# A change to a kernel

A Trainium2 kernel in raw Bass. Each change is traced through the code before it is run; then its result is given, and at the end why.

## The inputs

The reference program's inputs, by name, type and shape:

~~~text
x: float32 [4, 1024, 512]
ctx_1024: float32 [4, 1601, 512]
mask_1x1xSxS2_ik0: int32 [1, 1, 1024, 1601]
L0_attn_k: float32 [1, 2048, 512]
L0_attn_v: float32 [1, 2048, 512]
L0_attn_scale_factor: float32 [1]
L0_attn_dropout_p: float32 [1]
L0_xattn_Wq_w: float32 [512, 512]
L0_xattn_Wq_b: float32 [512]
L0_xattn_Wk_w: float32 [512, 512]
L0_xattn_Wk_b: float32 [512]
L0_xattn_Wv_w: float32 [512, 512]
L0_xattn_Wv_b: float32 [512]
L0_xattn_Wo_w: float32 [512, 512]
L0_xattn_Wo_b: float32 [512]
L0_ffn_w_shared_in: float32 [512, 1024]
L0_ffn_w_shared_out: float32 [512, 512]
L0_ffn_w1_shared: float32 [512, 1024]
L0_ffn_w2: float32 [8, 512, 512]
L0_ffn_w_gate: float32 [512, 8]
L0_ffn_gate_bias: float32 [8]
~~~

## The kernel

This version passes the check below. Parts that the changes do not touch are left out, as marked.

~~~python
import concourse.bass as bass
from concourse import mybir
from concourse.alu_op_type import AluOpType as ALU
from contextlib import ExitStack
import itertools
import numpy as np
F32 = mybir.dt.float32
F32R = mybir.dt.float32r
BF16 = mybir.dt.bfloat16
I32 = mybir.dt.int32
U32 = mybir.dt.uint32
ACT = mybir.ActivationFunctionType
# ... lines 13 to 15 left out
B, S, D = 4, 1024, 512
TOK = B * S
DC = D // P
T1 = 2048
T1C = T1 // P
# ... lines 21 to 23 left out
BANK = 512
# ... lines 25 to 33 left out
def allocator(ctx, nc, tag):
    def sb(name, shape, dt=F32):
        return ctx.enter_context(nc.sbuf_tensor(f"{tag}_{name}", shape, dt))
    def ps(name, shape, dt=F32):
        return ctx.enter_context(nc.psum_tensor(f"{tag}_{name}", shape, dt))
    def sem(name):
        return nc.alloc_semaphore(f"{tag}_{name}")
    return sb, ps, sem
def clear_semaphores(nc, earlier):
    nc.clear_and_free_semaphores(nc.allocated_since(earlier))
    nc.all_engine_barrier()
def make_identity(nc, ident, ident_b):
    with ExitStack() as ctx:
        _, _, sem = allocator(ctx, nc, "id")
        made = sem("made")
        with nc.Block() as block:
            @block.gpsimd
            def _(pool):
                pool.memset(ident[:, :], 0.0).then_inc(made, 1)
                pool.wait_ge(made, 1)
                pool.affine_select(out=ident[:, :], in_=ident[:, :], compare_op=ALU.not_equal,
                                   fill=1.0, base=0, pattern=[[-1, P]], channel_multiplier=1).then_inc(made, 1)
                pool.wait_ge(made, 2)
                pool.tensor_copy(ident_b[:, :], ident[:, :]).then_inc(made, 1)
def tokens(ap):
    return ap.rearrange("(t p) n -> t p n", p=P)
def one(ap, i):
    return ap[ds(i, 1)].squeeze(0)
def self_attention(nc, ident, x, k, v, x1, opening, weights, context):
    NB = T1 // BANK
    KB = BANK // P
    tiles = TOK // P
    SPREAD = B
    rows_of_scale = x.rearrange("b (j r) n -> b j r n", j=NB)[:, :, 0, :]
    k_t, v_t = tokens(k[0]), tokens(v[0])
    x_t, x1_t = tokens(x.rearrange("b s n -> (b s) n")), tokens(x1)
    with ExitStack() as ctx:
        sb, ps, sem = allocator(ctx, nc, "sa")
        kT = opening.keys
        vs = [sb(f"v_{part}", [P, T1C, D], F32R) for part in ("high", "low")]
        scale = sb("scale", [P, B, NB, D])
        x_norm, x_add = sb("x_norm", [P, D]), sb("x_add", [P, D])
        normed = sb("normed", [P, D])
        nT = [sb(f"nT_{part}", [P, DC, P], F32R) for part in ("high", "low")]
        scaled, prob = [opening.rows[:, n, :, :] for n in range(2)]
        pT = [sb(f"pT_{part}", [P, T1C, P], F32R) for part in ("high", "low")]
        out = sb("out", [P, D])
        stats, mean_var, var, rstd, power = sb("stats", [P, 6]), sb("mean_var", [P, 2]), sb("var", [P, 1]), sb("rstd", [P, 1]), sb("power", [P, 1])
# ... lines 82 to 88 stand in the diff
        last_ps = [scores[:, n, :].rearrange("p (c n) -> p c n", n=P) for n in range(NB)]
        nT_ps = ps("nT_ps", [P, DC, P])
# ... lines 91 to 97 stand in the diff
        weights_in, rows_in = [sem(f"weights_in{i}") for i in range(len(weights))], sem("rows_in")
        next_rows_in = sem("next_rows_in")
        last_turned, last_high, last_low = sem("last_turned"), sem("last_high"), sem("last_low")
        scale_stat, scale_root, scale_ready = sem("scale_stat"), sem("scale_root"), sem("scale_ready")
        norm_in = sem("norm_in")
        add_in = sem("add_in")
        stored = sem("stored")
        constant = sem("constant")
        stat = sem("stat")
        root = sem("root")
        normal = sem("normal")
        turned = sem("turned")
        nT_high, nT_low = sem("nT_high"), sem("nT_low")
        scored = sem("scored")
        scaled_to = sem("scaled_to")
        peak = sem("peak")
        exped = sem("exped")
        p_turned = sem("p_turned")
        pT_high, pT_low = sem("pT_high"), sem("pT_low")
        weighed = sem("weighed")
# ... lines 118 to 127 stand in the diff
            if n < GROUPS_W:
                return scale[:, n // DC, n % DC, :]
            return opening.rows[:, 0, n - GROUPS_W, :]
        def last_target(part, n):
            if n < GROUPS_W:
                return opening.weights[n // DC][part][:, :, n % DC * P:(n % DC + 1) * P]
            r = n - GROUPS_W
            return opening.cT[part][:, :, r * P:(r + 1) * P]
        with nc.Block() as block:
            @block.sync
            def _(sp):
                def load_norm(t):
                    sp.wait_ge(normal, t + 2)
                    sp.dma_start(x_norm[:, :], one(x_t, t)).then_inc(norm_in, 16)
                def load_add(t):
                    sp.wait_ge(summed, t + 2)
                    sp.dma_start(x_add[:, :], one(x_t, t)).then_inc(add_in, 16)
                def store(t):
# ... lines 146 to 172 stand in the diff
                    load_norm(t + 3)
                    load_add(t + 1)
                    store(t + 1)
                sp.wait_ge(scaled_to, NB * (tiles - S // P) + NB + 1)
                for w, weight in enumerate(weights):
                    sp.dma_start(scale[:, w, :, :], weight.rearrange("(r p) n -> p r n", p=P)).then_inc(weights_in[w], 16)
                for t in (tiles - 2, tiles - 1):
                    load_add(t)
                    if t == tiles - 1:
                        sp.wait_ge(exped, tiles + 2)
                        sp.dma_start(opening.rows[:, 0, 0:FULL, :],
                                     context[0][0:FULL * P, :].rearrange("(r p) n -> p r n", p=P)).then_inc(rows_in, 16)
                        sp.wait_ge(p_turned, NB * tiles + NB + 1)
                        sp.dma_start(opening.rows[:, 1, 0:FULL, :],
                                     context[0][FULL * P:2 * FULL * P, :].rearrange("(r p) n -> p r n", p=P)).then_inc(next_rows_in, 16)
                    store(t)
                sp.wait_ge(next_rows_in, 16)
                sp.wait_ge(stored, 16 * (tiles + 2))
            @block.gpsimd
            def _(pool):
                pool.sem_inc(root, 2)
                pool.memset(power[:, :], -0.5).then_inc(constant, 1)
                pool.wait_ge(constant, 1)
                pool.memset(scale_power[:, :], -0.5).then_inc(constant, 1)
                pool.wait_ge(constant, 2)
                def step(t):
                    pool.wait_ge(stat, t + 1)
                    pool.tensor_tensor(rstd[:, :], var[:, :], power[:, :], ALU.pow).then_inc(root, 1)
                def scale_step(b):
                    pool.wait_ge(scale_stat, b + 1)
                    pool.tensor_tensor(scale_rstd[:, :], scale_var[:, :], scale_power[:, :], ALU.pow).then_inc(scale_root, 1)
# ... lines 204 to 210 stand in the diff
                for b in range(1, B):
                    step(b + 1)
                    scale_step(b)
                with pool.Fori(0, tiles - B - 1) as t:
                    step(t + B + 1)
            @block.tensor
            def _(pe):
                def turn(t):
                    pe.wait_ge(normal, t + 3)
                    pe.wait_ge(nT_low, t)
                    for dc in range(DC):
                        last = pe.transpose(nT_ps[:, dc, :], normed[:, dc * P:(dc + 1) * P], ident[:, :])
                    last.then_inc(turned, 1)
                def turn_k(i):
                    wait_raw(pe, i)
                    if i >= len(k_ps):
                        pe.wait_ge(k_low, i - len(k_ps) + 1)
                    for dc in range(DC):
                        last = pe.transpose(k_ps[i % len(k_ps)][:, dc, :], raw[i % RAWS][:, dc * P:(dc + 1) * P], ident[:, :])
                    last.then_inc(k_turned, 1)
                def score(t, j):
                    if j == 0:
                        pe.wait_ge(nT_low, t + 1)
                    pe.wait_ge(scaled_to, NB * (t - 1) + j + 2 + NB)
                    for dc in range(DC):
                        last = matmul3(pe, scores[:, j, :], [n[:, dc, :] for n in nT],
                                       [kt[:, dc, j * BANK:(j + 1) * BANK] for kt in kT], dc == 0, dc == DC - 1)
                    last.then_inc(scored, 1)
                def turn_p(t, j):
                    if j == 0:
                        pe.wait_ge(exped, t + 3)
                    pe.wait_ge(pT_low, NB * t + j + 2)
                    for n in range(KB):
                        last = pe.transpose(pT_ps[j % 2][:, n, :], prob[:, j, n * P:(n + 1) * P], ident[:, :])
                    last.then_inc(p_turned, 1)
                def weigh(t, j):
                    if j == 0:
                        pe.wait_ge(summed, t + 2)
                    if isinstance(t, int) and t == 0 and j == 0:
                        wait_v_split(pe)
                    pe.wait_ge(pT_low, NB * t + j + 4)
                    for n in range(j * KB, (j + 1) * KB):
                        last = matmul3(pe, o_ps[:, :], [p[:, n, :] for p in pT], [w[:, n, :] for w in vs],
                                       n == 0, n == T1C - 1)
                    if j == NB - 1:
                        last.then_inc(weighed, 1)
                def turn_last(n):
                    if n == 0:
                        pe.wait_ge(scaled_to, NB * tiles + NB + 1)
                    if n < GROUPS_W and n % DC == 0:
                        pe.wait_ge(weights_in[n // DC], 16)
                    if n == GROUPS_W:
                        pe.wait_ge(rows_in, 16)
                    if n >= NB:
                        pe.wait_ge(last_low, n - NB + 1)
                    for dc in range(DC):
                        last = pe.transpose(last_ps[n % NB][:, dc, :], last_source(n)[:, dc * P:(dc + 1) * P], ident[:, :])
                    last.then_inc(last_turned, 1)
                def tile(t, ahead):
                    if ahead >= 1:
                        for j in range(NB - 1):
                            score(t + 1, j)
                    turn_p(t, 0)
                    turn_p(t, 1)
                    if ahead >= 1:
                        score(t + 1, NB - 1)
                    if ahead >= 2:
                        turn(t + 2)
                    for j in range(NB):
                        weigh(t, j)
                        if j + 2 < NB:
                            turn_p(t, j + 2)
                        for n in range(FULL) if ahead == 0 else ():
                            turn_last(FULL * j + n)
                    for n in range(FULL * NB, LAST_GROUPS) if ahead == 0 else ():
                        turn_last(n)
# ... lines 287 to 301 stand in the diff
                    tile(t + 1, 2)
                tile(tiles - 2, 1)
                tile(tiles - 1, 0)
            @block.scalar
            def _(act):
                def high_n(t):
                    act.wait_ge(turned, t + 3)
                    act.activation(nT[0][:, :, :], nT_ps[:, :, :], ACT.Copy).then_inc(nT_high, 1)
                def exp(t):
                    act.wait_ge(p_turned, NB * t + 1 + NB)
                    act.wait_ge(peak, t + 3)
                    act.activation(prob[:, :, :], scaled[:, :, :], ACT.Exp, bias=neg_max[:, 0:1],
                                   accum_out=total[:, 0:1]).then_inc(exped, 1)
                def high_p(t, j):
                    if j == 0:
                        act.wait_ge(weighed, t + 2)
                    act.wait_ge(p_turned, NB * t + j + 2 + NB)
                    act.activation(pT[0][:, j * KB:(j + 1) * KB, :], pT_ps[j % 2][:, :, :], ACT.Copy).then_inc(pT_high, 1)
                def high_last(n):
                    act.wait_ge(last_turned, n + 1)
                    act.activation(last_target(0, n), last_ps[n % NB], ACT.Copy).then_inc(last_high, 1)
                def tile(t, ahead):
                    high_p(t, 0)
                    high_p(t, 1)
                    if ahead >= 2:
                        high_n(t + 2)
                    for j in (2, 3):
                        high_p(t, j)
                        for n in range(FULL) if ahead == 0 else ():
                            high_last(FULL * (j - 2) + n)
                    for n in range(2 * FULL, LAST_GROUPS) if ahead == 0 else ():
                        high_last(n)
                    if ahead >= 1:
                        exp(t + 1)
                def high_k(i):
                    act.wait_ge(k_turned, i + 1)
                    act.activation(kT[0][:, :, i * P:(i + 1) * P], k_ps[i % len(k_ps)], ACT.Copy).then_inc(k_high, 1)
                def high_v(i):
                    wait_raw(act, T1C + i)
                    act.activation(vs[0][:, i, :], raw[(T1C + i) % RAWS], ACT.Copy).then_inc(v_high, 1)
                act.sem_inc(exped, 2)
                for i in range(T1C):
                    high_k(i)
                    if i == KB - 1:
# ... lines 346 to 355 stand in the diff
                tile(tiles - 1, 0)
            @block.vector
            def _(dve):
                def normalize(t):
                    dve.wait_ge(norm_in, 16 * (t + 1))
                    dve.wait_ge(root, t + 2)
                    dve.bn_stats(stats[:, :], x_norm[:, :])
                    dve.drain()
                    dve.bn_aggr(mean_var[:, :], stats[:, :])
                    dve.drain()
                    dve.tensor_scalar_add(var[:, :], mean_var[:, 1:2], EPS).then_inc(stat, 1)
                    dve.wait_ge(turned, t + 2)
                    dve.wait_ge(root, t + 3)
                    dve.tensor_scalar(normed[:, :], x_norm[:, :], mean_var[:, 0:1], rstd[:, 0:1],
                                      ALU.subtract, ALU.mult).then_inc(normal, 1)
                def low_n(t):
                    dve.wait_ge(nT_high, t + 1)
                    dve.tensor_tensor(nT[1][:, :, :], nT_ps[:, :, :], words(nT[0][:, :, :]), ALU.subtract).then_inc(nT_low, 1)
                def scale_block(t, j):
                    if j == 0:
                        dve.wait_ge(exped, t + 2)
                    dve.wait_ge(scored, NB * t + j + 1)
                    batch = scale[:, ds(t // (S // P), 1), j, :].squeeze(1)
                    if isinstance(t, int) and t == 0:
                        dve.wait_ge(scale_ready, 1)
                    dve.tensor_tensor(scaled[:, j, :], scores[:, j, :], batch, ALU.mult).then_inc(scaled_to, 1)
                def row_max(t):
                    dve.wait_ge(scaled_to, NB * (t + 1) + 1 + NB)
                    dve.tensor_reduce(neg_max[:, 0:1], scaled[:, :, :], AX.XY, ALU.max, negate=True).then_inc(peak, 1)
                def low_p(t, j):
                    dve.wait_ge(pT_high, NB * t + j + 1)
                    dve.tensor_tensor(pT[1][:, j * KB:(j + 1) * KB, :], pT_ps[j % 2][:, :, :],
                                      words(pT[0][:, j * KB:(j + 1) * KB, :]), ALU.subtract).then_inc(pT_low, 1)
                def invert(t):
                    dve.wait_ge(summed, t + 2)
                    dve.wait_ge(exped, t + 3)
                    dve.reciprocal(inv_total[:, :], total[:, :]).then_inc(inverse, 1)
                def add(t):
                    dve.wait_ge(weighed, t + 3)
                    dve.wait_ge(inverse, t + 1)
                    dve.wait_ge(add_in, 16 * (t + 1))
                    dve.wait_ge(stored, 16 * (t + 2))
                    dve.scalar_tensor_tensor(out[:, :], o_ps[:, :], inv_total[:, 0:1], x_add[:, :],
                                             ALU.mult, ALU.add).then_inc(summed, 1)
                def low_k(i):
                    dve.wait_ge(k_high, i + 1)
                    dve.tensor_tensor(kT[1][:, :, i * P:(i + 1) * P], k_ps[i % len(k_ps)],
                                      words(kT[0][:, :, i * P:(i + 1) * P]), ALU.subtract).then_inc(k_low, 1)
                def low_v(i):
                    dve.wait_ge(v_high, i + 1)
                    dve.tensor_tensor(vs[1][:, i, :], raw[(T1C + i) % RAWS], words(vs[0][:, i, :]),
                                      ALU.subtract).then_inc(v_low, 1)
                def scale_group(b, j):
                    if j == 0:
                        dve.wait_ge(scale_in[b], 16)
                    dve.bn_stats(scale_stats[:, j, :], scale[:, b, j, :])
# ... lines 412 to 418 left out
                def scale_normal(b, j):
                    dve.wait_ge(scale_root, b + 1)
                    last = dve.tensor_scalar(scale[:, b, j, :], scale[:, b, j, :], scale_mean_var[:, j, 0:1],
                                             scale_rstd[:, j:j + 1], ALU.subtract, ALU.mult)
                    if j == NB - 1:
                        last.then_inc(scale_ready, 1)
                        dve.wait_ge(scale_ready, b + 1)
                def low_last(n):
                    dve.wait_ge(last_high, n + 1)
                    dve.tensor_tensor(last_target(1, n), last_ps[n % NB], words(last_target(0, n)),
                                      ALU.subtract).then_inc(last_low, 1)
                def next_scales(t, j):
                    if isinstance(t, int) and 0 < t < B:
                        scale_normal(t, j)
                    if isinstance(t, int) and t + 1 < B:
                        scale_group(t + 1, j)
                def tile(t, ahead):
                    invert(t)
                    if ahead >= 2:
                        normalize(t + 2)
                    if ahead >= 1:
                        for j in range(NB - 1):
                            scale_block(t + 1, j)
                            next_scales(t, j)
                    low_p(t, 0)
                    low_p(t, 1)
                    if ahead >= 1:
                        scale_block(t + 1, NB - 1)
                        row_max(t + 1)
                    if ahead >= 2:
                        low_n(t + 2)
                    next_scales(t, NB - 1)
                    for j in (2, 3):
                        low_p(t, j)
                        for n in range(FULL) if ahead == 0 else ():
                            low_last(FULL * (j - 2) + n)
                    for n in range(2 * FULL, NB * FULL - FULL) if ahead == 0 else ():
                        low_last(n)
                    add(t)
                    for n in range(NB * FULL - FULL, LAST_GROUPS) if ahead == 0 else ():
                        low_last(n)
                dve.sem_inc(normal, 2)
                dve.sem_inc(scaled_to, NB + 1)
                dve.sem_inc(peak, 2)
                dve.sem_inc(pT_low, 3)
                dve.sem_inc(summed, 2)
                normalize(0)
# ... lines 466 to 491 stand in the diff
                with dve.Fori(0, tiles - 2 - B) as t:
                    tile(t + B, 2)
                tile(tiles - 2, 1)
                tile(tiles - 1, 0)
BLOCKS = 4
FULL = 3
TILES = [FULL] * (BLOCKS - 1) + [FULL + 1]
TILES_B = sum(TILES)
KEYS = [FULL * P] * (BLOCKS - 1) + [S2 - (BLOCKS - 1) * FULL * P]
MASKED = -1e9
QT = S // P
KT = (S2 + P - 1) // P
LAST = S2 - (KT - 1) * P
assert TILES_B == KT
WIDE = max(KEYS) + 1
class Opening:
    def __init__(self, nc, late, early):
        self.queries = late.enter_context(nc.sbuf_tensor("queries", [P, 2, GH, S], F32R, side="right"))
        weights = early.enter_context(nc.sbuf_tensor("weights", [P, 4, DC, D], F32R, side="right"))
        self.rows = early.enter_context(nc.sbuf_tensor("rows", [P, 2, 4, D], F32, side="right"))
        self.keys = [weights[:, :, :, :].rearrange("p w c n -> p (w c n)").rearrange("p (c n) -> p c n", n=T1),
                     self.queries[:, :, :, :].rearrange("p h j n -> p (h j n)").rearrange("p (c n) -> p c n", n=T1)]
        self.first, self.second = self.queries[:, 0, :, :], self.queries[:, 1, :, :]
        halves = self.second.rearrange("p j n -> p (j n)").rearrange("p (h c n) -> p h c n", h=2, n=D)
        self.wq = [halves[:, part, :, :] for part in range(2)]
        self.wk, self.wv = [[weights[:, 2 * w + part, :, :] for part in range(2)] for w in range(2)]
        self.weights = [self.wk, self.wv, self.wq]
        flat = self.first.rearrange("p j n -> p (j n)")
        size = DC * WIDE
        self.cT = [flat[:, part * size:(part + 1) * size].rearrange("p (c n) -> p c n", n=WIDE) for part in range(2)]
class MaskPreparation:
    ROUNDS = [(0, 8), (8, KT)]
    def __init__(self, sb, ps, sem, ident_b, mask, mask_q, mask_t, any_key):
        self.rows = mask[0, 0].rearrange("(t p) n -> t p n", p=P)
        self.ident_b, self.mask_q, self.mask_t, self.any_key = ident_b, mask_q, mask_t, any_key
        self.raw, self.zero, self.tile = sb("mk_raw", [P, S2], I32), sb("mk_zero", [P, S2], BF16), sb("mk_tile", [P, S2], BF16)
        self.none, self.some, self.weight = sb("mk_none", [P, 1]), sb("mk_some", [P, 1]), sb("mk_weight", [P, 1])
        self.some_b = sb("mk_some_b", [P, P], BF16)
        self.turned_ps, self.some_ps = ps("mk_turned_ps", [P, 8, P], BF16), ps("mk_some_ps", [P, BANK])
        self.raw_in, self.zeroed = sem("mk_raw_in"), sem("mk_zeroed")
        self.weighted, self.turned = sem("mk_weighted"), sem("mk_turned")
        self.copied, self.kept = sem("mk_copied"), sem("mk_kept")
    def load(self, sp, t):
        source = one(self.rows, t)
        sp.wait_ge(self.zeroed, t + 2)
        sp.dma_start(self.raw[:, :], source).then_inc(self.raw_in, 16)
    def vector(self, dve, t):
        dve.wait_ge(self.raw_in, 16 * (t + 1))
        dve.tensor_scalar(self.zero[:, :], self.raw[:, :], 0.0, None, ALU.is_equal).then_inc(self.zeroed, 1)
# ... lines 541 to 573 left out
def context_keys_values(nc, ident, ident_b, context, opening, bk, bv, mask, masks, kT_out, v_out, x1, q_rows):
    steps = B * BLOCKS
    wk, wv, rows = opening.wk, opening.wv, opening.rows
    with ExitStack() as ctx:
        sb, ps, sem = allocator(ctx, nc, "cxl")
# ... lines 579 to 614 left out
        def loops(eng, body):
# ... lines 616 to 620 left out
            with eng.Fori(0, B - 1) as b:
                batch(b, False)
            batch(B - 1, True)
        with nc.Block() as block:
            @block.sync
            def _(sp):
# ... lines 627 to 659 left out
                sp.wait_ge(v_stored, 16 * (TILES_B * B + 2))
# ... lines 661 to 671 left out
            def _(pe):
                def turn(b, q, r):
                    if r == 0:
                        pe.wait_ge(rows_in[q % 2], 16 * rows_arrived(b, q))
                    pe.wait_ge(cT_low, before(b, q) + max(r - 1, 0) + 3)
                    n = size(q, r)
                    for dc in range(DC):
                        last = pe.transpose(banks[:, r % 2, dc * n:(dc + 1) * n],
                                            rows[0:n, q % 2, r, dc * P:(dc + 1) * P], ident[0:n, 0:n])
                    last.then_inc(turned, 1)
                def keys(b, q, following):
                    s = BLOCKS * b + q
                    for hd in range(DC):
                        if following and hd < TILES[following[1]]:
                            turn(*following, hd)
# ... lines 687 to 722 left out
           banks[:, r % 2, 0:DC * n].rearrange("p (c n) -> p c n", c=DC), ACT.Copy).then_inc(cT_high, 1)
# ... lines 724 to 750 left out
            words(cT[q % 2][0][:, :, first:first + n]), ALU.subtract).then_inc(cT_low, 1)
                def low_k(b, q, following):
                    s = BLOCKS * b + q
                    for hd in range(DC):
                        if following and hd < TILES[following[1]]:
                            low_c(*following, hd)
                        dve.wait_ge(k_high, 4 * s + hd + 1)
                        dve.scalar_tensor_tensor(
                 kT[1][:, hd, 0:KEYS[q]], outs[:, hd, 0:KEYS[q]], k_bias[:, hd:hd + 1],
                 words(kT[0][:, hd, 0:KEYS[q]]), ALU.add, ALU.subtract).then_inc(k_low, 1)
# ... lines 761 to 770 left out
                def normalize_queries(s):
                    norm.normalize(dve, q_rows[s], q_rows[s], s).then_inc(normed, 1)
# ... lines 773 to 775 left out
                def body(b, q, following):
                    low_k(b, q, following(1))
# ... lines 778 to 785 left out
class LayerNorm:
# ... lines 787 to 807 left out
    def normalize(self, dve, out, rows, s):
        dve.wait_ge(self.root, s + 3)
        for r in range(self.R):
            last = dve.tensor_scalar(out[:, r, :], rows[:, r, :], self.mean_var[:, r, 0:1], self.rstd[:, r:r + 1],
                                     ALU.subtract, ALU.mult)
        return last
# ... lines 814 to 842 left out
def maximum_of_slot(dve, scores, mask_q, half, slot, unread, maxima):
    j_qt, kb, qt = slot // MB, slot % MB, slot // MB % QB
    return dve.tensor_tensor_reduce(
        out=unread[slot % 2][:, :], in0=scores[:, 0:MKEYS],
        in1=mask_q[:, half * QB + qt, MFIRST[kb]:MFIRST[kb] + MKEYS], scale=1.0, scalar=LOWEST,
# ... lines 848 to 857 left out
class FirstOutputs:
    def __init__(self, late, nc, first, queries_1, mask_q_flat):
        self.rows = late.enter_context(nc.sbuf_tensor("first_rows", [P, QB, D], F32, side="right"))
# ... lines 861 to 866 left out
        raw = mask_q_flat[:, :].bitcast(F32)
        raw = [raw[:, n * size:(n + 1) * size].rearrange("p (c n) -> p c n", n=D) for n in range(3)]
        self.wo_rows, self.o_in, self.next_o_in = raw
# ... lines 870 to 875 left out
def project_queries(nc, ident, x1, wq, bq, any_key, qT_out, rows, first, kT, qT, v, mask_q, row):
# ... lines 877 to 886 left out
    with ExitStack() as ctx:
        sb, ps, sem = allocator(ctx, nc, "pql")
# ... lines 889 to 899 left out
        high_n, low_n = sem("high_n"), sem("low_n")
# ... lines 901 to 907 left out
        with nc.Block() as block:
            @block.sync
            def _(sp):
# ... lines 911 to 936 left out
                for st in stored:
                    sp.wait_ge(st, 16 * 2 * B)
# ... lines 939 to 954 left out
            def _(pe):
                def turn(s, r):
                    n = R * s + r
                    if s >= 2:
                        pe.wait_ge(normal, s - 1)
                    if n >= 2:
                        pe.wait_ge(low_n, n - 1)
                    for dc in range(DC):
                        last = pe.transpose(banks[:, r % 2, dc, :], rows[s % 2][:, r, dc * P:(dc + 1) * P], ident[:, :])
                    last.then_inc(turned, 1)
# ... lines 965 to 981 left out
                for r in range(R):
                    turn(0, r)
                for s in range(steps):
                    pe.wait_ge(low_n, R * (s + 1))
                    for hd in range(DC):
# ... lines 987 to 991 left out
                        if s + 1 < steps:
                            turn(s + 1, hd)
# ... lines 994 to 999 left out
            def _(act):
                def high(s, r):
# ... lines 1002 to 1004 left out
                    act.activation(nT[s % 2][0][:, :, r * P:(r + 1) * P], banks[:, r % 2, :, :], ACT.Copy).then_inc(high_n, 1)
# ... lines 1006 to 1019 left out
            def _(dve):
# ... lines 1021 to 1023 left out
                def normalize(s):
                    norm.normalize(dve, rows[s % 2], rows[s % 2], s - 2).then_inc(normal, 1)
                def low(s, r):
                    dve.wait_ge(high_n, R * s + r + 1)
# ... lines 1028 to 1045 left out
                for s in range(steps):
                    for hd in range(DC):
# ... lines 1048 to 1056 left out
                        if hd == 2 and s + 2 < steps:
                            normalize(s + 2)
# ... lines 1059 to 1065 left out
def cross_attention(nc, ident, ident_b, kT, qT, v, mask_q, mask_t, row, oT, first, queries_1, probs, any_key, outputs, Wo, bo, x1):
    HALF = S // BANK
    units = B * GROUPS * HALF
# ... lines 1069 to 1077 left out
    SCALE = float(1.0 / np.sqrt(np.float32(DK)))
    with ExitStack() as ctx:
        sb, ps, sem = allocator(ctx, nc, "xa")
# ... lines 1081 to 1119 left out
        def wait_added(eng, u, kt, own):
# ... lines 1121 to 1124 left out
            if kt in own["dve"]:
                eng.wait_ge(dve_added, PAIRS * (DVE_ADDS * u + own["dve"].index(kt) + 1) + 1 + PAIRS * DVE_ADDS)
            else:
                eng.wait_ge(pool_added, PAIRS * (POOL_ADDS * u + max(own["pool"].index(kt), 1)) + 1 + PAIRS * POOL_ADDS)
        def loops(eng, unit):
# ... lines 1130 to 1132 left out
            with eng.Fori(0, units // (2 * HALF) - 1) as it:
                four(it * (2 * HALF), False)
            four(units - 2 * HALF, True)
        def later_loops(eng, unit, last_unit):
# ... lines 1137 to 1140 left out
            with eng.Fori(0, units // four - 1) as it:
# ... lines 1142 to 1146 left out
        with nc.Block() as block:
# ... lines 1148 to 1323 left out
            def _(act):
# ... lines 1325 to 1339 left out
                def exp(u, kt, ring, own):
                    n, keys = KT * u + kt, keys_of(kt)
                    act.wait_ge(weighed, n - RING + 2 + RING)
                    wait_added(act, u, kt - RING, own)
                    for pr in range(PAIRS):
                        act.wait_ge(scored, PAIRS * n + pr + 1)
                        act.activation(prob[ring][pr][0:keys, :, :], scores[pr][0:keys, :, :], ACT.Exp,
                                       scale=SCALE).then_inc(exped, 1)
                def unit(u, par, half, at, more):
                    for kt in range(KT):
                        if kt + 1 < KT:
                            exp(u, kt + 1, (at + kt + 1) % RING, OWN if more else OWN_LAST)
                        elif more:
                            exp(u + 1, 0, (at + KT) % RING, OWN)
# ... lines 1354 to 1368 left out
                exp(0, 0, 0, OWN)
# ... lines 1370 to 1487 left out
class TileTables:
# ... lines 1489 to 1501 left out
    def fill(self, nc, dve, h, next_row, first_row):
# ... lines 1503 to 1517 left out
        source = self.whole
        for n in range(3):
            skip, target = 1 << n, ends[n % 2]
            dve.tensor_copy(target[:, 0:skip], source[:, 0:skip])
            dve.tensor_tensor(target[:, skip:E], source[:, skip:E], source[:, 0:E - skip], ALU.add)
            dve.drain()
            source = target
        dve.tensor_tensor(self.shift[:, :], source[:, :], self.whole[:, :], ALU.subtract)
        dve.tensor_scalar(self.step[:, :], self.whole[:, :], -float(P), float(REGION[h]), ALU.mult, ALU.add)
        dve.tensor_tensor(past, number.unsqueeze(2).broadcast_to(shape), each_tile(source[:, :]), ALU.is_ge)
# ... lines 1528 to 1548 left out
def hidden_layers(nc, ident, oT, outputs, x1, w_in, w_gate, gate_bias, x2, hT, sorted_in, plan, w_out, ws):
# ... lines 1550 to 1557 left out
    with ExitStack() as keep:
# ... lines 1559 to 1572 left out
        with ExitStack() as ctx:
# ... lines 1574 to 1583 left out
            raw = [g_raw[:, :, :], raw_t, two_chunks(hidden[:, :, :]), two_chunks(rows2[:, :, :]), raw_t]
            raw += [late_raw[:, :, :]] * DC
# ... lines 1586 to 1596 left out
            before, ones_b, behind = sb("before", [P, P], BF16), sb("ones_b", [P, P], BF16), sb("behind", [P, 1])
# ... lines 1598 to 1611 left out
            high_n, low_n = sem("high_n"), sem("low_n")
# ... lines 1613 to 1627 left out
            with nc.Block() as block:
                @block.sync
                def _(sp):
# ... lines 1631 to 1661 left out
                    def load_piece(n):
# ... lines 1663 to 1666 left out
                        sp.dma_start(raw[n], pieces[n][0]).then_inc(w_loaded[n], 16)
# ... lines 1668 to 1728 left out
                def _(pe):
# ... lines 1730 to 1737 left out
                    def turn(s, r):
                        pe.wait_ge(normal, s + 3)
                        if s:
                            pe.wait_ge(low_n, R * s + r + 2)
                        for dc in range(DC):
                            last = pe.transpose(turned_of(s, r)[:, dc, :], rows2[:, r, dc * P:(dc + 1) * P], ident[:, :])
                        last.then_inc(turned, 1)
# ... lines 1745 to 1778 left out
                    def body(s, half, more):
                        for r in range(R) if more else ():
                            project(s + 1, r)
                            if s == 0 and r == 1:
                                for turn_r in range(R):
                                    turn(0, turn_r)
# ... lines 1785 to 1791 left out
                        for n in range(R, NH):
                            if more:
                                turn(s + 1, n - R)
# ... lines 1795 to 1800 left out
                def _(act):
# ... lines 1802 to 1805 left out
                    def split_n(s, half, r):
                        act.wait_ge(turned, R * s + r + 1)
                        act.activation(nT[half][0][:, :, r * P:(r + 1) * P], turned_of(s, r), ACT.Copy).then_inc(high_n, 1)
                    def high_piece(n):
                        act.wait_ge(w_loaded[n], 16)
                        act.activation(pieces[n][1], raw[n], ACT.Copy).then_inc(w_high, 1)
# ... lines 1812 to 1843 left out
                def _(dve):
# ... lines 1845 to 1859 left out
                    def normalize(s):
                        if s:
                            dve.wait_ge(turned, R * s)
                        norm.normalize(dve, rows2, rows, s).then_inc(normal, 1)
                    def low_piece(n):
                        dve.wait_ge(w_high, n + 1)
                        dve.tensor_tensor(pieces[n][2], raw[n], words(pieces[n][1]), ALU.subtract).then_inc(w_low, 1)
                    def start():
                        statistics(0)
                        normalize(0)
# ... lines 1870 to 1885 left out
                        normalize(1)
                        low_piece(4)
                    def split_n(s, half, r):
                        dve.wait_ge(high_n, R * s + r + 1)
# ... lines 1890 to 1955 left out
                    def body(s, half, more):
                        if s == 0:
                            start()
                        elif more:
# ... lines 1960 to 1962 left out
                            normalize(s + 1)
# ... lines 1964 to 1993 left out
def experts(nc, ident, hT, x2, shared, sorted_in, sorted_out, ws, w2, plan, y):
    tiles = TOK // P
    FIRST = PART_TILES[0]
# ... lines 1997 to 2004 left out
    with ExitStack() as ctx:
        sb, ps, sem = allocator(ctx, nc, "ex")
# ... lines 2007 to 2031 left out
        def through(eng, first, count, body):
            whole = count // RING
            with eng.Fori(0, whole) as n:
# ... lines 2035 to 2044 left out
        with nc.Block() as block:
            @block.sync
            def _(sp):
# ... lines 2048 to 2059 left out
                def load_sum(t):
# ... lines 2061 to 2064 left out
                    source = shared_t if t < FIRST else x_t
                    sp.dma_start(sums[t % SUMS], one(source, t)).then_inc(sum_in[t % SUMS], 16)
# ... lines 2067 to 2079 left out
                through(sp, ROUTED, ROUTED_TILES[0], lambda i, slot, turn: load_routed(0, i, slot))
# ... lines 2081 to 2119 left out
            def _(pe):
                def turn_rows(g, slot, turn):
                    pe.wait_ge(src_in[slot], 16 * (turn + 1))
# ... lines 2123 to 2139 left out
                def routed(part, count):
                    first = STARTS[part]
                    def body(i, slot, turn):
                        turn_rows(first + i + 1, (slot + 1) % RING, turn + (slot + 1) // RING)
# ... lines 2144 to 2164 left out
            def _(act):
# ... lines 2166 to 2181 left out
                def keep(part, i, slot, turn):
                    n = STARTS[part] - ROUTED + i
                    place = one(tokens(sorted_out[part]), i)
                    act.wait_ge(rows_out[slot], 16 * (turn - ROUTED // RING + 1))
# ... lines 2186 to 2189 left out
                def routed(part, count):
                    def body(i, slot, turn):
                        high_routed(STARTS[part] - ROUTED + i + 1, (slot + 1) % RING)
                        keep(part, i, slot, turn)
# ... lines 2194 to 2213 left out
            def _(dve):
# ... lines 2215 to 2256 left out
                through(dve, ROUTED, ROUTED_TILES[0], lambda i, slot, turn: low_routed(ROUTED + i, slot))
# ... lines 2258 to 2271 left out
def decoder_layer(nc, x, context, mask, k, v, Wq, bq, Wk, bk, Wv, bv, Wo, bo, w_shared_in, w_shared_out, w1, w2,
# ... lines 2273 to 2276 left out
    kT = [dram(f"kT_{part}", [B, D, S2]) for part in ("high", "low")]
    qT = [dram(f"qT_{part}", [B, D, S]) for part in ("high", "low")]
    values = dram("values", [B, GROUPS, S2, P])
    row = dram("row", [H, P])
    oT = dram("oT", [B * GROUPS, P, S])
# ... lines 2282 to 2286 left out
    with ExitStack() as ctx:
# ... lines 2288 to 2296 left out
        with ExitStack() as masks:
            mask_q_flat = masks.enter_context(nc.sbuf_tensor("mask_q", [P, QT * S2], BF16))
# ... lines 2299 to 2326 left out
def kernel(**inputs):
# ... lines 2328 to 2338 left out
    return result.results[0]["out_y"].reshape(B, S, D)
~~~

## The check

Each version is built for the chip and then run in the instruction-level simulator with its race detector on. The run must end, and the outputs must be finite and agree with the reference within bounds. A version can fail by a data race, a semaphore race, a deadlock, NaN or inf, wrong values, a read of memory that it has not written, or a refusal by the build. The simulator fills memory that was never written with NaN and refuses most reads of bytes that still belong to an earlier tile. The race detector takes semaphore waits and drains, with what follows from them, as order. Queue order serves between TensorE's matmuls and transposes, except in the row-tile case below; on another engine it does not order a compute instruction's write after an earlier compute instruction's read, whatever the distance. It also counts as data races, when nothing orders them, two engines on one PSUM bank and 32-partition quadrant, reads included; two matmuls from different row tiles of one tiling mode into one bank and quadrant; and two Pool instructions in which different Q7 cores both read or both write the same 16 partitions, the cores being counted from each operand's start partition. A wait on an engine's compute instruction covers its earlier compute instructions. Most reads of SBUF or PSUM bytes last written under another tensor's name are refused, padding included.

## Change 1, to the kernel above

~~~diff
--- before.py
+++ after.py
@@ -82,7 +82,11 @@
         neg_max, total, inv_total = sb("neg_max", [P, 1]), sb("total", [P, 1]), sb("inv_total", [P, 1])
         spare = sb("spare", [P, D])
         raw = [prob[:, j, :] for j in range(NB)] + [out[:, :], x_add[:, :], spare[:, :]]
+        raw += [scale[:, b, j, :] for b in range(B - 1, 0, -1) for j in range(NB)]
         RAWS = len(raw)
+        ARRIVALS = 10
+        POOL_V = T1C // 2
+        IN_PROB, IN_SCALE = RAWS + NB - T1C, RAWS - T1C
         scale_stats, scale_mean_var = sb("scale_stats", [P, NB, 6]), sb("scale_mean_var", [P, NB, 2])
         scale_var, scale_rstd, scale_power = sb("scale_var", [P, NB]), sb("scale_rstd", [P, NB]), sb("scale_power", [P, NB])
         scores = ps("scores", [P, NB, BANK])
@@ -91,7 +95,7 @@
         pT_ps = [ps(f"pT_ps{i}", [P, KB, P]) for i in range(2)]
         o_ps = ps("o_ps", [P, D])
         k_ps = [pT_ps[0][:, :, :], pT_ps[1][:, :, :], o_ps[:, :].rearrange("p (c n) -> p c n", n=P)]
-        raw_in = [sem(f"raw_in{i}") for i in range(RAWS)]
+        raw_in = [sem(f"raw_in{i}") for i in range(ARRIVALS)]
         k_turned, k_high, k_low = sem("k_turned"), sem("k_high"), sem("k_low")
         v_high, v_low, v_low_pool = sem("v_high"), sem("v_low"), sem("v_low_pool")
         scale_in = [sem(f"scale_in{b}") for b in range(B)]
@@ -118,10 +122,10 @@
         inverse = sem("inverse")
         summed = sem("summed")
         def wait_raw(eng, m):
-            eng.wait_ge(raw_in[m % RAWS], 16 * (m // RAWS + 1))
+            eng.wait_ge(raw_in[m % ARRIVALS], 16 * (m // ARRIVALS + 1))
         def wait_v_split(eng):
-            eng.wait_ge(v_low, T1C // 2)
-            eng.wait_ge(v_low_pool, T1C // 2)
+            eng.wait_ge(v_low_pool, POOL_V)
+            eng.wait_ge(v_low, T1C - POOL_V)
         GROUPS_W = len(weights) * DC
         LAST_GROUPS = GROUPS_W + FULL
         def last_source(n):
@@ -146,27 +150,30 @@
                     sp.wait_ge(summed, t + 3)
                     sp.dma_start(one(x1_t, t), out[:, :]).then_inc(stored, 16)
                 def load_raw(m):
-                    gone = m - RAWS
+                    gone = m - ARRIVALS
                     if 0 <= gone < T1C:
                         sp.wait_ge(k_turned, gone + 1)
                     elif gone >= T1C:
-                        sp.wait_ge(v_low_pool if gone % 2 else v_low, (gone - T1C) // 2 + 1)
+                        sp.wait_ge(v_high, gone - T1C + 1)
                     source = one(k_t, m) if m < T1C else one(v_t, m - T1C)
-                    sp.dma_start(raw[m % RAWS], source).then_inc(raw_in[m % RAWS], 16)
+                    sp.dma_start(raw[m % RAWS], source).then_inc(raw_in[m % ARRIVALS], 16)
                 def load_scale(b):
                     sp.dma_start(scale[:, b, :, :], rows_of_scale[b].partition_broadcast(P)).then_inc(scale_in[b], 16)
                 sp.sem_inc(stored, 32)
                 load_norm(0)
                 for m in range(2 * T1C):
                     load_raw(m)
-                    if m == KB - 1:
+                    if m == T1C - 1:
                         load_scale(0)
                     if m == 2 * KB:
                         load_norm(1)
                 load_norm(2)
-                for b in range(1, B):
+                sp.wait_ge(k_turned, T1C)
+                sp.wait_ge(v_low_pool, IN_SCALE)
+                load_scale(1)
+                wait_v_split(sp)
+                for b in range(2, B):
                     load_scale(b)
-                wait_v_split(sp)
                 load_add(0)
                 store(0)
                 with sp.Fori(0, tiles - 3) as t:
@@ -204,7 +211,7 @@
                 step(0)
                 scale_step(0)
                 step(1)
-                for i in range(1, T1C, 2):
+                for i in range(POOL_V):
                     pool.wait_ge(v_high, i + 1)
                     pool.tensor_tensor(vs[1][:, i, :], raw[(T1C + i) % RAWS], words(vs[0][:, i, :]),
                                        ALU.subtract).then_inc(v_low_pool, 1)
@@ -287,15 +294,14 @@
                 pe.sem_inc(turned, 2)
                 pe.sem_inc(p_turned, NB + 1)
                 pe.sem_inc(weighed, 2)
-                for i in range(3 * KB):
+                for i in range(KB):
                     turn_k(i)
-                    if i == KB - 1:
-                        turn(0)
+                turn(0)
                 for j in range(NB):
+                    for i in range((j + 1) * KB, min(j + 2, NB) * KB):
+                        turn_k(i)
                     pe.wait_ge(k_low, KB * (j + 1))
                     score(0, j)
-                    for i in range(3 * KB, 4 * KB) if j == 0 else ():
-                        turn_k(i)
                 turn(1)
                 tile(0, 2)
                 with pe.Fori(0, tiles - 3) as t:
@@ -346,10 +352,11 @@
                         high_n(0)
                 for i in range(T1C):
                     high_v(i)
+                    if i == POOL_V:
+                        high_n(1)
                     if i == T1C - 3:
-                        high_n(1)
-                wait_v_split(act)
-                exp(0)
+                        act.wait_ge(v_low_pool, IN_PROB)
+                        exp(0)
                 with act.Fori(0, tiles - 2) as t:
                     tile(t, 2)
                 tile(tiles - 2, 1)
@@ -466,26 +473,18 @@
                 for i in range(KB):
                     low_k(i)
                 low_n(0)
+                for i in range(KB, T1C):
+                    low_k(i)
+                normalize(1)
                 for j in range(NB):
                     scale_group(0, j)
-                for i in range(KB, 3 * KB):
-                    low_k(i)
                 for j in range(NB):
                     scale_normal(0, j)
-                scale_block(0, 0)
-                for i in range(3 * KB, 4 * KB):
-                    low_k(i)
-                normalize(1)
-                scale_block(0, 1)
-                for i in (0, 2, 4):
-                    low_v(i)
-                scale_block(0, 2)
-                for i in (6, 8, 10):
-                    low_v(i)
-                scale_block(0, 3)
+                for j in range(NB):
+                    scale_block(0, j)
                 low_n(1)
                 row_max(0)
-                for i in (12, 14):
+                for i in range(POOL_V, T1C):
                     low_v(i)
                 for t in range(B):
                     tile(t, 2)
~~~

### Trace

1. The hunks, in order.
 - Hunk 1: `raw` gains 12 slices of `scale` (b = 3, 2, 1). RAWS goes from 7 to 19, with ARRIVALS = 10, POOL_V = 8, IN_PROB = 19+4-16 = 7 and IN_SCALE = 3.
 - Hunk 2: there are ten `raw_in` semaphores.
 - Hunk 3: `wait_raw` goes by ARRIVALS, and `wait_v_split` asks 8 of Pool and 8 of VectorE.
 - Hunk 4: `load_raw` waits on the consumer of m-10, `load_scale(0)` moves to m = 15, and `load_scale(1..3)` get new waits.
 - Hunk 5: Pool splits V pieces 0..7.
 - Hunk 6: TensorE order of `turn_k`, `turn(0)` and `score(0, j)`.
 - Hunk 7: ScalarE places `high_n(1)` after V piece 8 and `exp(0)` after piece 13.
 - Hunk 8: VectorE runs every `low_k`, then `normalize(1)`, then the scale statistics and `scale_block`, then low V pieces 8..15.

2. Hunk 1, slots. Slots 0-3 are prob, 4 out, 5 x_add, 6 spare, 7-10 scale[3], 11-14 scale[2], 15-18 scale[1]. K pieces m = 0..15 take slots 0..15. V pieces: m = 16..18 take scale[1] j = 1..3, m = 19..22 prob, m = 23 out, m = 24 x_add, m = 25 spare, m = 26..29 scale[3], m = 30, 31 scale[2] j = 0, 1. So V pieces 0..2 lie in scale[1] and 3..6 in prob, matching IN_SCALE = 3 and IN_PROB = 7.

3. Hunks 2-4: can a load overwrite a slot still being read? m = 19 reuses slot 0 (m = 0) and waits `k_turned` >= 10. m = 25 waits `k_turned` >= 16. m = 26 reuses slot 7 (K piece 7) after that, and m = 31 reuses slot 12. Every reuse distance is 19 while the wait covers distance 10, so no K piece is overwritten early.

4. Can arrivals on one `raw_in` mix? m = 20 increments `raw_in[0]` after `k_turned` >= 11, which means TensorE has passed its wait for m = 10. m = 26 increments `raw_in[6]` after `v_high` >= 1, so ScalarE has passed `wait_raw` for m = 16. Pool and VectorE wait on `v_high`, not on `raw_in`. At most one transfer per semaphore is in flight, so the full 16 means landed, as the Trainium skill's DMA page requires.

5. Scale loads. `load_scale(0)` touches scale[0], which is not in `raw`. `load_scale(1)` follows `k_turned` >= 16 (K piece 15 in slot 15) and `v_low_pool` >= 3, which itself implies `v_high` >= 3. `load_scale(2)`, `load_scale(3)` and `load_add(0)` follow `wait_v_split(sp)`, counts 8 and 8. `range(POOL_V)` on Pool gives 8, and `range(POOL_V, T1C)` on VectorE gives 8.

6. Hunk 6, TensorE. `turn_k(0..3)` then `turn(0)`. For j = 0 pieces 4..7, j = 1 pieces 8..11, j = 2 pieces 12..15, j = 3 none: 16 in all. `score(0, j)` needs `scaled_to` >= j + 2, at most 5, met by the initial NB + 1 = 5. `score(0, 0)` needs `nT_low` >= 1, from `low_n(0)`, which needs only `turn(0)` and `high_n(0)`. The `k_low` waits are met, since VectorE now does `low_k(4..15)` with no foreign wait between. No cycle there.

7. Hunk 7, ScalarE. `exp(0)` overwrites prob. V pieces 3..6 are read by ScalarE and Pool; `act.wait_ge(v_low_pool, IN_PROB)` = 7 covers both, because Pool waits `v_high` i + 1 first. The max comes from `row_max(0)`, which precedes `low_v(8)` on VectorE, so `exp(0)` before `high_v(14)` makes no loop by itself. `high_n(1)` waits `turned` >= 4, set by `turn(1)` after all of `score(0, *)`, hence nT is free.

8. Hunk 8, VectorE: what does the moved `normalize(1)` wait for?
 - `norm_in` >= 32: `load_norm(1)` comes after m = 8 and waits `normal` >= 3, given by `normalize(0)`. Met.
 - `root` >= 3: 2 from `pool.sem_inc(root, 2)` plus `step(0)`. Met.
 - It then increments `stat` to 2 and waits `turned` >= 3, given by `turn(0)`. Met.
 - `dve.wait_ge(root, t + 3)` = 4: this needs Pool's `step(1)`.

9. What stands before `step(1)` on Pool? Context lines of hunk 5 give `step(0)`, `scale_step(0)`, `step(1)`, unchanged. `scale_step(0)` begins with `pool.wait_ge(scale_stat, b + 1)` = 1. Pool's stream halts at that wait, so `step(1)` cannot issue.

10. Who raises `scale_stat` to 1? The statistics that `scale_step` consumes (`scale_var`) come out of `scale_group(0, j)` on VectorE. The increment itself is in that function's left-out tail. The printed opening increments are `stored` (sync), `root` (Pool), `turned`, `p_turned`, `weighed` (TensorE), `exped` (ScalarE), and `normal`, `scaled_to`, `peak`, `pT_low`, `summed` (VectorE); none gives `scale_stat`. The old order called `scale_group(0, *)` before `normalize(1)`. The new order reads `low_k(4..15)`, `normalize(1)`, and only then `for j in range(NB): scale_group(0, j)`.

11. Values at the stop: `root` = 3, `stat` = 2, `scale_stat` = 0. VectorE waits `root` >= 4 inside `normalize(1)`; Pool waits `scale_stat` >= 1 inside `scale_step(0)`. Each needs an instruction queued behind the other's wait. Could an earlier `scale_group` call exist? Before `normalize(1)` the VectorE stream holds only `normalize(0)`, `low_k` and `low_n(0)`; `next_scales` calls lie inside `tile`, later still. Nothing closes the question, so the cycle stands on every schedule.

12. Knock-on effects: TensorE stops in `turn(1)` on `normal` >= 4; SP stops in `load_norm(2)` or earlier on `v_high`; ScalarE stops at `high_n(1)`. All descend from the same pair.

13. Weighing: buffer reuse, arrival semaphores and the V split hold in the parts traced. The certain fault is the two-engine cycle between VectorE's `normalize(1)` and Pool's `scale_step(0)`, met during the opening of self-attention, with no race found ahead of it. The expected result is a deadlock.

Verdict before the run: it deadlocks (chance of passing: 3 in 100).

### Result

The version deadlocked.

~~~text
DeadlockException: Deadlock detected!
simulate(): machine quiescent with 28 timeline(s) still parked — deadlock:
  core 0 I-1047: parked on SemWait { wait: SyncWait { sync_type: semaphore, id: 153, ant_name: Some("sa_turned"), wait_mode: sem_ge_imm, wait_value: Some(4), wait_reg: None }, receive_overhead_ns: 8 }
  core 0 I-1220: parked on SemWait { wait: SyncWait { sync_type: semaphore, id: 151, ant_name: Some("sa_root"), wait_mode: sem_ge_imm, wait_value: Some(4), wait_reg: None }, receive_overhead_ns: 7 }
[cut]
~~~

## Trying a fix

Steps 8 to 11 found it. I-1220 on `sa_root` at 4 fits VectorE in `normalize(1)`; I-1047 on `sa_turned` at 4 fits ScalarE's `high_n(1)`, downstream. The other parked entries are cut. Repair: issue `scale_group(0, j)` before `normalize(1)`, freeing Pool's `step(1)` while keeping the new opening order.

~~~diff
--- before.py
+++ after.py
@@ -476,7 +476,7 @@
                 for i in range(KB, T1C):
                     low_k(i)
-                normalize(1)
                 for j in range(NB):
                     scale_group(0, j)
+                normalize(1)
                 for j in range(NB):
                     scale_normal(0, j)
~~~

`scale_group(0, j)` waits only for `load_scale(0)`, which SP issues once `k_turned` reaches 6, so Pool should pass `scale_step(0)` and reach `step(1)`. The two normalizations use separate statistics tensors. The risk is a race the deadlock hid, in V pieces lying in `prob` or `scale`, or in the left-out tail of `scale_group`. The printed waits on `v_low_pool`, `v_low`, `v_high` and `peak` order those reuses without a second cycle, so a pass is likely. Chance of passing: 88 in 100.

The patched version passed the check.

The run confirms that with `scale_group(0, j)` first the opening gets through and no hidden race shows; it was not run on a chip. That `scale_group` waits for nothing but `load_scale(0)` rested on its left-out tail. The patch cures the cycle and keeps the rest of the change, but `normalize(1)` now queues behind the first scale statistics. By the printed waits it could also stand after the `scale_normal(0, j)` loop; that order was not run.

## Why change 1 failed

The deciding rule comes from the code: an engine's wait holds back everything later in its stream, so two engines must meet their mutual waits in compatible orders. The old opening protected this by calling `scale_group(0, j)` before `normalize(1)`, matching Pool's `scale_step(0)` before `step(1)`. The Trainium skill's page on debugging hangs lists unsatisfiable semaphore waits as a cause, so a chip would hang too (not run).

The trace in hindsight. The forecast was right, by the real cause. Steps 8 to 11 decided it, and the pass after reordering only VectorE's calls bears them out.

Step 12 leaves open a stop that cannot occur: SP stopping earlier than `load_norm(2)` on `v_high`. The last `load_raw`, m = 31, needs `v_high` >= 6, and ScalarE reaches 9 before it parks in `high_n(1)`, so SP stops in `load_norm(2)` on `normal` >= 4.

Step 10 rested on the left-out tail of `scale_group` for the `scale_stat` increment, and said so. The pass of the patched version supports the reuse and arrival counts of steps 3 to 5 in the simulator.

To carry over. When work is reordered on one engine, compare its new order of waits and increments with the unchanged order on each partner engine: here VectorE's `scale_group(0, j)` and `normalize(1)` had to match the order of Pool's `scale_step(0)` and `step(1)`.
